# A change to a kernel

A Trainium2 kernel in raw Bass. Each change is traced through the code before it is run; then its result is given, and at the end why.

## The inputs

From the reference program:

~~~python
kernel_name = 'mk_gnn_resnorm_d1_gnn_r32_c59dbb'
_drawn_inputs = setup_inputs
def setup_inputs(seed: int=0):
    np.random.seed(seed)
    _w = jnp.asarray
    def _rec_inputs():
        import jax
        import jax.numpy as jnp
        _gk = jax.random.key(seed)
        x = -0.0003713 + 1 * jax.random.normal(jax.random.fold_in(_gk, 1), (3125, 256), jnp.float32)
        src = jax.random.randint(jax.random.fold_in(_gk, 2), (50000,), 0, 3125, jnp.int32)
        dst = jax.random.randint(jax.random.fold_in(_gk, 3), (50000,), 0, 3125, jnp.int32)
        _o = jnp.argsort(dst, stable=True)
        src = src[_o]
        dst = dst[_o]
        edge_type_8 = jax.random.randint(jax.random.fold_in(_gk, 12), (50000,), 0, 8, jnp.int32)
        return (x, src, dst, edge_type_8)
    x, src, dst, edge_type_8 = _rec_inputs()
    def _L0_gnn_setup():
        import jax, jax.numpy as jnp
        import numpy as np
        N, E = (50000, 25000)
        IN = HID = OUT = 256
        K = 3
        def _gcn_norm(edge_index, num_nodes):
            row, col = (edge_index[0], edge_index[1])
            deg = jax.ops.segment_sum(jnp.ones((edge_index.shape[1],), jnp.float32), col, num_segments=num_nodes)
            dis = jnp.where(deg > 0, jax.lax.rsqrt(jnp.maximum(deg, 1.0)), 0.0)
            return dis[row] * dis[col]
        def _tagconv(x, src, dst, norm, W, b):
            out = x @ W[0]
            h = x
            for k in range(1, K + 1):
                msg = norm[:, None] * h[src]
                h = jax.ops.segment_sum(msg, dst, num_segments=x.shape[0])
                out = out + h @ W[k]
            return out + b
        key = jax.random.key(seed)
        ks = jax.random.split(key, 9)
        s = 0.02
        return {'x': jax.random.normal(ks[0], (N, IN), dtype=jnp.float32), 'edge_index': jax.random.randint(ks[1], (2, E), 0, N, dtype=jnp.int32), 'edge_type': jax.random.randint(ks[2], (E,), 0, 8, dtype=jnp.int32), 'W1': jax.random.normal(ks[3], (K + 1, IN, HID), dtype=jnp.float32) * s, 'b1': jnp.zeros((HID,), dtype=jnp.float32), 'W2': jax.random.normal(ks[4], (K + 1, HID, HID), dtype=jnp.float32) * s, 'b2': jnp.zeros((HID,), dtype=jnp.float32), 'W3': jax.random.normal(ks[5], (K + 1, HID, OUT), dtype=jnp.float32) * s, 'b3': jnp.zeros((OUT,), dtype=jnp.float32)}
    _L0_gnn_all = _L0_gnn_setup()
    _L0_gnn_in = {k: v for k, v in _L0_gnn_all.items() if k in ('W1', 'b1', 'W2', 'b2', 'W3', 'b3')}
    del _L0_gnn_all
    return {'x': x, 'src': src, 'dst': dst, 'edge_type_8': edge_type_8, 'L0_gnn_W1': _L0_gnn_in['W1'], 'L0_gnn_b1': _L0_gnn_in['b1'], 'L0_gnn_W2': _L0_gnn_in['W2'], 'L0_gnn_b2': _L0_gnn_in['b2'], 'L0_gnn_W3': _L0_gnn_in['W3'], 'L0_gnn_b3': _L0_gnn_in['b3']}
def setup_inputs(seed=0):
    import zlib
    import numpy as np
    out = dict(_drawn_inputs(seed))
    spreads = {'L0_gnn_b1': (0.0, 0.544), 'L0_gnn_b2': (0.0, 0.1), 'L0_gnn_b3': (0.0, 0.1)}
    factors = {'L0_gnn_W1': 3.608}
    for name, (base, spread) in spreads.items():
        noise = np.random.default_rng([zlib.crc32(name.encode()), seed]).standard_normal(out[name].shape)
        drawn = base * np.exp(spread * noise) if base else spread * noise
        out[name] = jnp.asarray(drawn.astype(out[name].dtype))
    for name, factor in factors.items():
        out[name] = (out[name] * factor).astype(out[name].dtype)
    return out
~~~

## The kernel

This version passes the check below.

~~~python
from contextlib import ExitStack
import concourse.bass as bass
from concourse import mybir
P = 128
N = 3125
E = 50000
F = 256
NT = 25
NP = NT * P
TAIL = N - (NT - 1) * P
GW = 11
NG = 285
BG = 95
NQ = 3
KEYS = NT * GW
WIN = 256
GRAN = 16
NR = 8
SB_ = 6
NB = 4
RB = 4
SC = 2048.0
SV = 16.0
EPS = 1e-5
ALU = mybir.AluOpType
ACT = mybir.ActivationFunctionType
AX = mybir.AxisListType
F32 = mybir.dt.float32
F16 = mybir.dt.float16
F8 = mybir.dt.float8e4
I32 = mybir.dt.int32
I16 = mybir.dt.int16
def rows(t):
    return P if t < NT - 1 else TAIL
def schedule():
    out = [("T", 0, 0), ("T", 0, 1)]
    for t in range(NT):
        if t + 2 < NT:
            out.append(("T", 0, t + 2))
        out.append(("P", 0, 3, t))
    for L in range(3):
        for k in (2, 1, 0):
            for t in range(NT):
                out.append(("P", L, k, t))
                if k == 0 and L < 2:
                    if t >= 1:
                        out.append(("T", L + 1, t - 1))
                    if t >= 2:
                        out.append(("P", L + 1, 3, t - 2))
        if L < 2:
            out.append(("T", L + 1, NT - 1))
            out.append(("P", L + 1, 3, NT - 2))
            out.append(("P", L + 1, 3, NT - 1))
    return out
def bass_tag_gnn_layernorm(nc, x, table, heads, Ws, bs, out):
    SCHED = schedule()
    pe_no, v_no, t_no = {}, {}, {}
    for it in SCHED:
        if it[0] == "T":
            t_no[it[1:]] = len(t_no)
        else:
            pe_no[it[1:]] = len(pe_no)
            if it[2] > 0:
                v_no[it[1:]] = len(v_no)
    vbuf = {(L, k): (L + 3 - k) % 2 for L in range(3) for k in (3, 2, 1)}
    with ExitStack() as ctx:
        def sb(name, shape, dt):
            return ctx.enter_context(nc.sbuf_tensor(name, shape, dt))
        def ps(name, shape, dt):
            return ctx.enter_context(nc.psum_tensor(name, shape, dt))
        def sem(name):
            return ctx.enter_context(nc.semaphore(name))
        A8 = sb("A8", [P, NT, NP], F8)
        V = [sb(f"V{i}", [P, NT, 512], F16) for i in range(2)]
        gT = sb("gT", [P, NT, 2, 2, P], F16)
        Whl = sb("Whl", [P, 3, 2, 4, 512], F16)
        bb = sb("bb", [P, 3, F], F32)
        identf = sb("identf", [P, P], F32)
        iotaB = sb("iotaB", [P, P], F16)
        iotaK = sb("iotaK", [P, KEYS + 1], F16)
        ones16 = sb("ones16", [P, 2], F16)
        thr = sb("thr", [P, 2, NQ], F32)
        cnt = sb("cnt", [P, 4], F32)
        idx = sb("idx", [P, 4], I32)
        dg = sb("dg", [P, 8, NT], F32)
        cst = sb("cst", [P, 5, NT], F32)
        xr = sb("xr", [P, RB, F], F32)
        t1 = sb("t1", [P, RB, F], F32)
        t2 = sb("t2", [P, 2, F], F32)
        w = sb("w", [P, RB, F], F32)
        g = sb("g", [P, RB, F], F32)
        lnb = sb("lnb", [P, RB, 12], F32)
        epst = sb("epst", [P, 2], F32)
        Wraw = V[0][:, :, :].rearrange("p a b -> p (a b)")[:, 0:12288].bitcast(F32).rearrange(
            "p (l c k n) -> p l c k n", l=3, c=2, k=4)
        v1 = V[1][:, :, :].rearrange("p a b -> p (a b)")
        Wsc = v1[:, 0:4096].bitcast(F32).rearrange("p (m n) -> p m n", m=8)
        KB = v1[:, 4096:4096 + 2 * NQ * 4 * BG].bitcast(F32).rearrange("p (q m e) -> p q m e", q=NQ, m=4)
        oh = v1[:, 6400:6400 + NR * 404].rearrange("p (r e) -> p r e", r=NR)
        g1 = gT[:, :, :, :, :].rearrange("p a b c d -> p (a b c d)")
        H = g1[:, 0:6250].bitcast(I32)
        junk = g1[:, 6256:6256 + N]
        G = g1[:, 9472:9472 + 3072].bitcast(I32).rearrange("p (q s e) -> p q s e", q=NQ, s=2)
        tmi = w[:, 0:2, :]
        tmf = t1
        bank = [ps(f"pb{i}", [P, 512], F32) for i in range(8)]
        PB = bank[0:NB]
        TB = bank[NB:NB + 2]
        DG = bank[7]
        names = ("s_h s_w s_b s_cst s_cnt s_idx s_gat s_wk s_ki s_kt s_kb s_oh s_vis s_ev s_deg s_dg s_sq s_cs "
                 "s_whi s_wp s_x s_ps s_a1 s_d1 s_a2 s_v s_gx s_g s_tp s_th s_tl s_z s_ln s_sd s_o s_out s_dd").split()
        S = {n: sem(n) for n in names}
        s_xl = [sem(f"s_xl{i}") for i in range(RB)]
        s_ol = [sem(f"s_ol{i}") for i in range(RB)]
        s_gl = [sem(f"s_gl{i}") for i in range(NQ)]
        block = ctx.enter_context(nc.Block())
        def deg_after(t):
            return min(NG - 1, (P * (t + 1) - 1) // GW)
        @block.sync
        def _(sp):
            def store(t):
                sp.wait_ge(S["s_o"], t + 1)
                sp.dma_start(out[t * P:t * P + rows(t), :], g[0:rows(t), t % RB, :]).then_inc(s_ol[t % RB], 16)
            sp.dma_start(H[0:BG, :], heads.rearrange("(a n) -> a n", a=1).broadcast_to([BG, N])).then_inc(S["s_h"], 16)
            for L in range(3):
                for c in range(2):
                    sp.dma_start(Wraw[:, L, c, :, :], Ws[L][:, c * P:(c + 1) * P, :].rearrange("k f n -> f k n"))\
                      .then_inc(S["s_w"], 16)
            for L in range(3):
                sp.dma_start(bb[:, L, :], bs[L].rearrange("(a n) -> a n", a=1).broadcast_to([P, F])).then_inc(S["s_b"], 16)
            for i in range(2 * NT):
                t = i % NT
                if i >= RB:
                    if i - RB < NT:
                        sp.wait_ge(S["s_gx"], i - RB + 1)
                    else:
                        sp.wait_ge(S["s_z"], i - RB - NT + 1)
                sp.dma_start(xr[0:rows(t), i % RB, :], x[t * P:t * P + rows(t), :]).then_inc(s_xl[i % RB], 16)
                if i - NT - RB >= 0:
                    store(i - NT - RB)
            for t in range(NT - RB, NT):
                store(t)
            for i in range(RB):
                sp.wait_ge(s_ol[i], 16 * len(range(i, NT, RB)))
        @block.gpsimd
        def _(pool):
            pool.memset(identf[:, :], 0.0).then_inc(S["s_cst"], 1)
            pool.iota(thr[:, 0, :], pattern=[[GW * BG, NQ]], base=0, channel_multiplier=GW,
                      allow_small_or_imprecise_dtypes=True).then_inc(S["s_cst"], 1)
            pool.iota(thr[:, 1, :], pattern=[[GW * BG, NQ]], base=5, channel_multiplier=GW,
                      allow_small_or_imprecise_dtypes=True).then_inc(S["s_cst"], 1)
            pool.iota(iotaB[:, :], pattern=[[1, P]], base=0, channel_multiplier=0,
                      allow_small_or_imprecise_dtypes=True).then_inc(S["s_cst"], 1)
            pool.iota(iotaK[:, :], pattern=[[1, KEYS + 1]], base=-5, channel_multiplier=0,
                      allow_small_or_imprecise_dtypes=True).then_inc(S["s_cst"], 1)
            pool.memset(ones16[:, :], 1.0).then_inc(S["s_cst"], 1)
            pool.memset(epst[:, :], EPS).then_inc(S["s_cst"], 1)
            pool.memset(A8[:, :, (NG - 1) * GW:NP], 0.0).then_inc(S["s_cst"], 1)
            pool.wait_ge(S["s_cst"], 1)
            pool.affine_select(out=identf[:, :], in_=identf[:, :], compare_op=ALU.not_equal, fill=1.0, base=0,
                               pattern=[[-1, P]], channel_multiplier=1).then_inc(S["s_cst"], 1)
            for q in range(NQ):
                pool.wait_ge(S["s_idx"], q + 1)
                pool.indirect_dma_start(G[0:BG, q, :, :].rearrange("p s e -> p (s e)"), None, table[:, :],
                                        bass.IndirectOffsetOnAxis(ap=idx[0:BG, q:q + 1], axis=0)).then_inc(s_gl[q], 16)
            for L in range(3):
                raw = Wraw[:, L].rearrange("p c k n -> p (c k) n")
                sc = Wsc
                hl = Whl[:, L].rearrange("p c k n -> p (c k) n")
                if L == 0:
                    pool.wait_ge(S["s_w"], 96)
                else:
                    pool.wait_ge(S["s_wp"], 3 * L)
                pool.tensor_scalar(sc, raw, SV * SC, None, ALU.mult).then_inc(S["s_wp"], 1)
                pool.wait_ge(S["s_whi"], L + 1)
                pool.wait_ge(S["s_wp"], 3 * L + 1)
                pool.tensor_scalar(raw, hl[:, :, 0:F], SC, None, ALU.mult).then_inc(S["s_wp"], 1)
                pool.wait_ge(S["s_wp"], 3 * L + 2)
                pool.tensor_tensor(hl[:, :, F:512], sc, raw, ALU.subtract).then_inc(S["s_wp"], 1)
        @block.scalar
        def _(act):
            act.wait_ge(S["s_w"], 96)
            for L in range(3):
                act.activation(Whl[:, L].rearrange("p c k n -> p (c k) n")[:, :, 0:F],
                               Wraw[:, L].rearrange("p c k n -> p (c k) n"), ACT.Copy, scale=SV).then_inc(S["s_whi"], 1)
            act.wait_ge(S["s_cst"], 8)
            for gi in range(NG):
                n = min(GW, N - gi * GW)
                act.wait_ge(S["s_vis"], gi + 1)
                act.activation(A8[:, :, gi * GW:gi * GW + n],
                               bank[gi % SB_][:, 0:KEYS].rearrange("p (a w) -> p a w", w=GW)[:, :, 0:n],
                               ACT.Copy, saturate=False).then_inc(S["s_ev"], 1)
            act.wait_ge(S["s_dg"], 2)
            act.activation(dg[:, 2, :], dg[:, 1, :], ACT.Sqrt).then_inc(S["s_sq"], 1)
            act.wait_ge(S["s_cs"], 1)
            def g_first(t):
                r = rows(t)
                act.wait_ge(s_xl[t % RB], 16 * (t // RB + 1))
                if t >= RB:
                    act.wait_ge(S["s_tp"], t - RB + 1)
                act.activation(g[:, t % RB, :], xr[:, t % RB, :], ACT.Copy,
                               scale=cst[:, 2, t:t + 1]).then_inc(S["s_gx"], 1)
            g_first(0)
            g_first(1)
            g_first(2)
            for it in SCHED:
                if it[0] == "T":
                    _, L, t = it
                    j = t_no[(L, t)]
                    act.wait_ge(S["s_tp"], j + 1)
                    act.activation(gT[:, t, :, 0, :], TB[j % 2][:, 0:F].rearrange("p (c m) -> p c m", c=2),
                                   ACT.Copy, scale=1.0 / SC).then_inc(S["s_th"], 1)
                    if L == 0 and t + 3 < NT:
                        g_first(t + 3)
                    continue
                _, L, k, t = it
                e = pe_no[(L, k, t)]
                act.wait_ge(S["s_ps"], e + 1)
                if e >= RB:
                    act.wait_ge(S["s_d1"], e - RB + 1)
                lo = PB[e % NB][:, F:512]
                if k > 0:
                    sc = cst[:, 0, t:t + 1]
                elif L < 2:
                    sc = 1.0 / SV
                else:
                    sc = cst[:, 4, t:t + 1]
                act.activation(t1[:, e % RB, :], lo, ACT.Copy, scale=sc).then_inc(S["s_a1"], 1)
                if k > 0:
                    v = v_no[(L, k, t)]
                    act.wait_ge(S["s_d1"], e + 1)
                    act.activation(V[vbuf[(L, k)]][:, t, 0:F], w[:, e % RB, :], ACT.Copy,
                                   scale=1.0 / SC).then_inc(S["s_a2"], 1)
                elif L == 2:
                    act.wait_ge(S["s_ln"], t + 1)
                    act.activation(lnb[:, t % RB, 8:9], lnb[:, t % RB, 7:8], ACT.Sqrt,
                                   bias=epst[:, 0:1]).then_inc(S["s_sd"], 1)
        @block.tensor
        def _(pe):
            pe.wait_ge(S["s_cst"], 9)
            done = 0
            def degree(t):
                pe.wait_ge(S["s_ev"], deg_after(t) + 1)
                for a in range(NT):
                    mm = pe.matmul(DG[:, t:t + 1], A8[:, a, t * P:(t + 1) * P], ones16[:, 0:1],
                                   start=(a == 0), stop=(a == NT - 1))
                mm.then_inc(S["s_deg"], 1)
            for q in range(NQ):
                pe.wait_ge(S["s_ki"], q + 1)
                for m in range(4):
                    src = tmf[0:BG, 2 + m // 2, (m % 2) * P:(m % 2 + 1) * P]
                    mm = pe.transpose(bank[6][:, m * P:m * P + BG], src, identf[0:BG, 0:BG])
                mm.then_inc(S["s_kt"], 1)
                for gl in range(BG):
                    gi = q * BG + gl
                    if gi >= SB_:
                        pe.wait_ge(S["s_ev"], gi - SB_ + 1)
                    for k in range(2):
                        vis = 2 * gi + k
                        pe.wait_ge(S["s_oh"], vis + 1)
                        mm = pe.matmul(bank[gi % SB_][:, 0:KEYS], oh[:, vis % NR, 0:P],
                                       oh[:, vis % NR, P:P + KEYS], start=(k == 0), stop=(k == 1))
                    mm.then_inc(S["s_vis"], 1)
                    if done < NT - 1 and gi >= deg_after(done) + 5:
                        degree(done)
                        done += 1
            while done < NT:
                degree(done)
                done += 1
            pe.wait_ge(S["s_wp"], 9)
            for it in SCHED:
                if it[0] == "T":
                    _, L, t = it
                    j = t_no[(L, t)]
                    if L == 0:
                        pe.wait_ge(S["s_gx"], t + 1)
                    else:
                        pe.wait_ge(S["s_g"], j - NT + 1)
                    if j >= 2:
                        pe.wait_ge(S["s_tl"], j - 1)
                    for c in range(2):
                        mm = pe.transpose(TB[j % 2][:, c * P:(c + 1) * P], g[:, j % RB, c * P:(c + 1) * P],
                                          identf[:, :])
                    mm.then_inc(S["s_tp"], 1)
                    continue
                _, L, k, t = it
                e = pe_no[(L, k, t)]
                if e >= NB:
                    pe.wait_ge(S["s_d1"], e - NB + 1)
                if k == 3:
                    pe.wait_ge(S["s_tl"], t_no[(L, t)] + 1)
                acc = PB[e % NB]
                for c in range(2):
                    pe.matmul(acc[:, :], gT[:, t, c, 0, :], Whl[:, L, c, k, :], start=(c == 0), stop=False,
                              skip_group_check=True)
                    mm = pe.matmul(acc[:, F:512], gT[:, t, c, 1, :], Whl[:, L, c, k, 0:F], start=False,
                                   stop=(k == 3 and c == 1), skip_group_check=True)
                if k < 3:
                    src = V[vbuf[(L, k + 1)]]
                    for a in range(NT):
                        if t == 0:
                            pe.wait_ge(S["s_v"], v_no[(L, k + 1, a)] + 1)
                        mm = pe.matmul(acc[:, :], A8[:, a, t * P:(t + 1) * P], src[:, a, :], start=False,
                                       stop=(a == NT - 1), skip_group_check=True)
                mm.then_inc(S["s_ps"], 1)
        @block.vector
        def _(dve):
            H16 = H.bitcast(I16).rearrange("p (n two) -> p n two", two=2)[:, :, 0]
            dve.wait_ge(S["s_h"], 16)
            dve.wait_ge(S["s_cst"], 3)
            for q in range(NQ):
                dve.tensor_scalar(junk[0:BG, :], H16[0:BG, :], thr[0:BG, 0, q:q + 1], None, ALU.is_lt, ALU.add,
                                  accum_out=cnt[0:BG, q:q + 1]).then_inc(S["s_cnt"], 1)
                dve.wait_ge(S["s_cnt"], q + 1)
                dve.tensor_scalar(idx[0:BG, q:q + 1], cnt[0:BG, q:q + 1], -1.0, 0.0, ALU.add,
                                  ALU.max).then_inc(S["s_idx"], 1)
            kk = 0
            def link(ins):
                nonlocal kk
                kk += 1
                ins.then_inc(S["s_wk"], 1)
                dve.wait_ge(S["s_wk"], kk)
            dve.wait_ge(S["s_cst"], 9)
            for q in range(NQ):
                dve.wait_ge(s_gl[q], 16)
                s_, d_ = G[0:BG, q, 0, :], G[0:BG, q, 1, :]
                ai = w[0:BG, 0, :].bitcast(I32)
                bi = w[0:BG, 1, :].bitcast(I32)
                dl, sq = w[0:BG, 2, :], w[0:BG, 3, :]
                if q:
                    dve.wait_ge(S["s_kt"], q)
                link(dve.tensor_scalar(ai, s_, 7, None, ALU.logical_shift_right))
                link(dve.tensor_scalar(bi, s_, P - 1, None, ALU.bitwise_and))
                link(dve.tensor_copy(t1[0:BG, 3, :], bi))
                link(dve.tensor_scalar(dl, d_, thr[0:BG, 1, q:q + 1], None, ALU.subtract))
                link(dve.tensor_tensor(sq, dl, dl, ALU.mult))
                link(dve.tensor_scalar(t1[0:BG, 0, :], sq, 25.5, 1000.0, ALU.is_gt, ALU.mult))
                link(dve.scalar_tensor_tensor(t1[0:BG, 1, :], ai, float(GW), dl, ALU.mult, ALU.add))
                dve.tensor_tensor(t1[0:BG, 2, :], t1[0:BG, 0, :], t1[0:BG, 1, :], ALU.add).then_inc(S["s_ki"], 1)
                dve.wait_ge(S["s_kt"], q + 1)
                dve.tensor_copy(KB[:, q, :, :], bank[6][:, :].rearrange("p (m e) -> p m e", m=4)[:, :, 0:BG])\
                   .then_inc(S["s_kb"], 1)
                dve.wait_ge(S["s_kb"], q + 1)
                for gl in range(BG):
                    gi = q * BG + gl
                    for k in range(2):
                        vis = 2 * gi + k
                        if vis >= NR:
                            dve.wait_ge(S["s_vis"], (vis - NR) // 2 + 1)
                        dve.tensor_scalar(oh[:, vis % NR, 0:P], iotaB[:, :], KB[:, q, 2 + k, gl:gl + 1], None,
                                          ALU.is_equal)
                        dve.tensor_scalar(oh[:, vis % NR, P:P + KEYS], iotaK[:, 0:KEYS], KB[:, q, k, gl:gl + 1],
                                          None, ALU.is_equal).then_inc(S["s_oh"], 1)
            nd = 0
            def dl_(ins):
                nonlocal nd
                nd += 1
                ins.then_inc(S["s_dd"], 1)
                dve.wait_ge(S["s_dd"], nd)
            dve.wait_ge(S["s_deg"], NT)
            dve.tensor_copy(dg[:, 0, :], DG[:, 0:NT]).then_inc(S["s_dg"], 1)
            dve.wait_ge(S["s_dg"], 1)
            dve.tensor_scalar(dg[:, 1, :], dg[:, 0, :], 1.0, None, ALU.max).then_inc(S["s_dg"], 1)
            dve.wait_ge(S["s_dg"], 2)
            dl_(dve.reciprocal(dg[:, 3, :], dg[:, 1, :]))
            dl_(dve.tensor_scalar(dg[:, 4, :], dg[:, 0, :], 1.0, None, ALU.min))
            dl_(dve.tensor_tensor(cst[:, 0, :], dg[:, 3, :], dg[:, 4, :], ALU.mult))
            dl_(dve.tensor_scalar(cst[:, 1, :], cst[:, 0, :], SC, None, ALU.mult))
            dve.wait_ge(S["s_sq"], 1)
            dl_(dve.reciprocal(dg[:, 5, :], dg[:, 2, :]))
            dl_(dve.tensor_tensor(dg[:, 6, :], dg[:, 5, :], dg[:, 1, :], ALU.mult))
            dl_(dve.tensor_tensor(dg[:, 7, :], dg[:, 6, :], dg[:, 2, :], ALU.add))
            dl_(dve.tensor_scalar(cst[:, 2, :], dg[:, 7, :], 0.5 * SC, None, ALU.mult))
            dl_(dve.reciprocal(dg[:, 5, :], dg[:, 7, :]))
            dl_(dve.tensor_scalar(cst[:, 3, :], dg[:, 5, :], 2.0 / SV, None, ALU.mult))
            dve.tensor_scalar(cst[:, 4, :], dg[:, 5, :], 2.0 / (SV * SC), None, ALU.mult).then_inc(S["s_cs"], 1)
            dve.wait_ge(S["s_cs"], 1)
            dve.wait_ge(S["s_b"], 48)
            ng = 0
            for it in SCHED:
                if it[0] == "T":
                    _, L, t = it
                    j = t_no[(L, t)]
                    dve.wait_ge(S["s_th"], j + 1)
                    dve.scalar_tensor_tensor(gT[:, t, :, 1, :], gT[:, t, :, 0, :], -SC,
                                             TB[j % 2][:, 0:F].rearrange("p (c m) -> p c m", c=2),
                                             ALU.mult, ALU.add).then_inc(S["s_tl"], 1)
                    continue
                _, L, k, t = it
                e = pe_no[(L, k, t)]
                hi = PB[e % NB][:, 0:F]
                we = w[:, e % RB, :]
                if k > 0:
                    dve.wait_ge(S["s_a1"], e + 1)
                    v = v_no[(L, k, t)]
                    vb = V[vbuf[(L, k)]]
                    dve.scalar_tensor_tensor(we, hi, cst[:, 1, t:t + 1], t1[:, e % RB, :], ALU.mult,
                                             ALU.add).then_inc(S["s_d1"], 1)
                    dve.wait_ge(S["s_a2"], v + 1)
                    dve.scalar_tensor_tensor(vb[:, t, F:512], vb[:, t, 0:F], -SC, we, ALU.mult,
                                             ALU.add).then_inc(S["s_v"], 1)
                elif L < 2:
                    j = t_no[(L + 1, t)]
                    dve.wait_ge(S["s_a1"], e + 1)
                    dl_(dve.scalar_tensor_tensor(t2[:, t % 2, :], bb[:, L, :], cst[:, 2, t:t + 1],
                                                 t1[:, e % RB, :], ALU.mult, ALU.add))
                    dve.scalar_tensor_tensor(we, hi, SC / SV, t2[:, t % 2, :], ALU.mult,
                                             ALU.add).then_inc(S["s_d1"], 1)
                    dve.wait_ge(S["s_d1"], e + 1)
                    dve.wait_ge(S["s_tp"], j - RB + 1)
                    dve.tensor_scalar(g[:, j % RB, :], we, 0.0, None, ALU.max).then_inc(S["s_g"], 1)
                else:
                    i = NT + t
                    dve.wait_ge(s_xl[i % RB], 16 * (i // RB + 1))
                    r = rows(t)
                    dve.tensor_tensor(t2[:, t % 2, :], xr[:, i % RB, :], bb[:, 2, :], ALU.add).then_inc(S["s_z"], 1)
                    dve.wait_ge(S["s_a1"], e + 1)
                    dve.scalar_tensor_tensor(we, hi, cst[:, 3, t:t + 1], t1[:, e % RB, :], ALU.mult,
                                             ALU.add).then_inc(S["s_d1"], 1)
                    dve.wait_ge(S["s_d1"], e + 1)
                    dve.wait_ge(S["s_z"], t + 1)
                    dl_(dve.tensor_tensor(we, we, t2[:, t % 2, :], ALU.add))
                    ln = lnb[:, t % RB, :]
                    dl_(dve.bn_stats(ln[:, 0:6], we))
                    dve.bn_aggr(ln[:, 6:8], ln[:, 0:6]).then_inc(S["s_ln"], 1)
                    dve.wait_ge(S["s_sd"], t + 1)
                    dl_(dve.reciprocal(ln[:, 9:10], ln[:, 8:9]))
                    if t >= RB:
                        dve.wait_ge(s_ol[t % RB], 16 * (t // RB))
                    dve.tensor_scalar(g[:, t % RB, :], we, ln[:, 6:7], ln[:, 9:10], ALU.subtract,
                                      ALU.mult).then_inc(S["s_o"], 1)
def kernel(**inputs):
    import numpy as _np
    import concourse.bacc as _bacc
    from concourse import mybir as _mybir
    from concourse.bass_utils import run_bass_kernel_spmd as _run
    nc = _bacc.Bacc("TRN2", target_bir_lowering=False, num_devices=1)
    src = _np.asarray(inputs["src"])
    dst = _np.asarray(inputs["dst"])
    pad = _np.full(WIN, -1, _np.int32)
    srcp = _np.concatenate([src, pad])
    dstp = _np.concatenate([dst, pad])
    at = _np.arange(0, E, GRAN)[:, None] + _np.arange(WIN)[None, :]
    arrays = {"x": _np.ascontiguousarray(inputs["x"]),
              "table": _np.ascontiguousarray(_np.concatenate([srcp[at], dstp[at]], axis=1)),
              "heads": _np.ascontiguousarray(dst[::GRAN])}
    for i in (1, 2, 3):
        arrays[f"W{i}"] = _np.ascontiguousarray(inputs[f"L0_gnn_W{i}"])
        arrays[f"b{i}"] = _np.ascontiguousarray(inputs[f"L0_gnn_b{i}"])
    ap = {k: nc.dram_tensor("in_" + k, v.shape, _mybir.dt.from_np(v.dtype), kind="ExternalInput").ap()
          for k, v in arrays.items()}
    out = nc.dram_tensor("out_0", (N, F), _mybir.dt.float32, kind="ExternalOutput").ap()
    bass_tag_gnn_layernorm(nc, ap["x"], ap["table"], ap["heads"], [ap["W1"], ap["W2"], ap["W3"]],
                           [ap["b1"], ap["b2"], ap["b3"]], out)
    r = _run(nc, [{"in_" + k: v for k, v in arrays.items()}], core_ids=[0])
    return r.results[0]["out_0"]
~~~

## The check

Each version is built for the chip and then run in the instruction-level simulator with its race detector on. The run must end, and the outputs must be finite and agree with the reference within bounds. A version can fail by a data race, a semaphore race, a deadlock, NaN or inf, wrong values, a read of memory that it has not written, or a refusal by the build. The simulator fills memory that was never written with NaN and refuses most reads of bytes that still belong to an earlier tile.

## Change 1, to the kernel above

~~~diff
--- before.py
+++ after.py
@@ -22,6 +22,12 @@
 SC = 2048.0
 SV = 16.0
 EPS = 1e-5
+NCH = -(-E // P)
+PT = 9
+LOW = 2.0 ** -10
+HIGH = 60000.0
+AMAX = 87.5
+NAM = 125
 ALU = mybir.AluOpType
 ACT = mybir.ActivationFunctionType
 AX = mybir.AxisListType
@@ -30,6 +36,7 @@
 F8 = mybir.dt.float8e4
 I32 = mybir.dt.int32
 I16 = mybir.dt.int16
+U8 = mybir.dt.uint8
 def rows(t):
     return P if t < NT - 1 else TAIL
 def schedule():
@@ -52,7 +59,175 @@
             out.append(("P", L + 1, 3, NT - 2))
             out.append(("P", L + 1, 3, NT - 1))
     return out
-def bass_tag_gnn_layernorm(nc, x, table, heads, Ws, bs, out):
+def general_path(nc, x, edges, Ws, bb, vd, out, A8, bank, cst, dg, w, g, lnb, identf, onesf, S, s_msg):
+    line = []
+    region = A8[:, :, :].rearrange("p a b -> p (a b)")
+    at = [0]
+    def take(n, dt=F32):
+        v = region[:, at[0]:at[0] + 4 * n].bitcast(dt)
+        at[0] += 4 * n
+        return v
+    gTs = take(2 * NP).rearrange("p (c n) -> p c n", c=2)
+    Wf = take(2048).rearrange("p (c k n) -> p c k n", c=2, k=4)
+    iot = take(PT * P)
+    oh = take(PT * P)
+    msg = take(F)
+    srcI = take(NCH, I32)
+    dstI = take(NCH, I32)
+    dstF = take(NCH)
+    tmI = take(NCH, I32)
+    dhi = take(NCH)
+    dlo = take(NCH)
+    sm = take(16)
+    smi = take(4, I32)
+    def op(name, fn, inc=1):
+        line.append((name, fn, inc))
+    def loop(fns, lp):
+        line.append(("loop", fns, lp))
+    op("sp", lambda e: e.sem_inc(S["s_turn"], 1), 0)
+    op("sp", lambda e: e.dma_start(srcI, edges[0, :, :]), 16)
+    op("sp", lambda e: e.dma_start(dstI, edges[1, :, :]), 16)
+    op("pool", lambda e: e.iota(iot, pattern=[[1, PT * P]], base=0, channel_multiplier=0,
+                                allow_small_or_imprecise_dtypes=True))
+    op("dve", lambda e: e.tensor_copy(dstF, dstI))
+    op("dve", lambda e: e.tensor_scalar(tmI, dstI, 7, None, ALU.logical_shift_right))
+    op("dve", lambda e: e.tensor_copy(dhi, tmI))
+    op("dve", lambda e: e.tensor_scalar(tmI, dstI, P - 1, None, ALU.bitwise_and))
+    op("dve", lambda e: e.tensor_copy(dlo, tmI))
+    op("dve", lambda e: e.memset(oh, 0.0))
+    DG = bank[7]
+    op("pe", lambda e: e.matmul(DG[:, 0:NT], oh[:, 0:P], oh[:, 0:NT], start=True, stop=False, skip_group_check=True))
+    loops = [0]
+    def deg_dve(e, i, n0):
+        e.wait_ge(S["s_ld"], i + n0)
+        e.tensor_scalar(oh[:, 0:P], iot[:, 0:P], dlo[:, bass.ds(i, 1)], None, ALU.is_equal)
+        e.tensor_scalar(oh[:, P:P + NT], iot[:, 0:NT], dhi[:, bass.ds(i, 1)], None,
+                        ALU.is_equal).then_inc(S["s_lp"], 1)
+    def deg_pe(e, i, n0):
+        e.wait_ge(S["s_lp"], i + n0 + 1)
+        e.matmul(DG[:, 0:NT], oh[:, 0:P], oh[:, P:P + NT], start=False, stop=False,
+                 skip_group_check=True).then_inc(S["s_ld"], 1)
+    loop({"dve": deg_dve, "pe": deg_pe}, 0)
+    op("dve", lambda e: e.tensor_copy(dg[:, 0, :], DG[:, 0:NT]))
+    op("dve", lambda e: e.tensor_scalar(dg[:, 1, :], dg[:, 0, :], 1.0, None, ALU.max))
+    op("act", lambda e: e.activation(dg[:, 2, :], dg[:, 1, :], ACT.Sqrt))
+    op("dve", lambda e: e.reciprocal(dg[:, 3, :], dg[:, 1, :]))
+    op("dve", lambda e: e.tensor_scalar(dg[:, 4, :], dg[:, 0, :], 1.0, None, ALU.min))
+    op("dve", lambda e: e.tensor_tensor(cst[:, 0, :], dg[:, 3, :], dg[:, 4, :], ALU.mult))
+    op("dve", lambda e: e.reciprocal(dg[:, 5, :], dg[:, 2, :]))
+    op("dve", lambda e: e.tensor_tensor(dg[:, 6, :], dg[:, 5, :], dg[:, 1, :], ALU.mult))
+    op("dve", lambda e: e.tensor_tensor(dg[:, 7, :], dg[:, 6, :], dg[:, 2, :], ALU.add))
+    op("dve", lambda e: e.tensor_scalar(cst[:, 2, :], dg[:, 7, :], 0.5, None, ALU.mult))
+    op("dve", lambda e: e.reciprocal(cst[:, 3, :], cst[:, 2, :]))
+    wt, wu = w[:, 0, :], w[:, 1, :]
+    gt, xt = g[:, 0, :], g[:, 1, :]
+    def turned(t):
+        for c in range(2):
+            op("pe", lambda e, c=c: e.transpose(bank[6][:, c * P:(c + 1) * P], gt[:, c * P:(c + 1) * P],
+                                                identf[:, :]))
+        op("dve", lambda e: e.tensor_copy(gTs[:, :, t * P:(t + 1) * P],
+                                          bank[6][:, 0:F].rearrange("p (c m) -> p c m", c=2)))
+    def project(L, k, t, acc, first):
+        for c in range(2):
+            op("pe", lambda e, c=c: e.matmul(acc, gTs[:, c, t * P:(t + 1) * P], Wf[:, c, k, :],
+                                             start=(first and c == 0), stop=False, skip_group_check=True))
+    def v_out(t, acc, b):
+        op("dve", lambda e: e.tensor_scalar(wt, acc, cst[:, 0, t:t + 1], None, ALU.mult))
+        op("sp", lambda e: e.dma_start(vd[b][t * P:(t + 1) * P, :], wt), 16)
+    op("dve", lambda e: e.memset(xt, 0.0))
+    for t in range(NT):
+        op("sp", lambda e, t=t: e.dma_start(xt[0:rows(t), :], x[t * P:t * P + rows(t), :]), 16)
+        op("dve", lambda e, t=t: e.tensor_scalar(gt, xt, cst[:, 2, t:t + 1], None, ALU.mult))
+        turned(t)
+    for L in range(3):
+        for c in range(2):
+            op("sp", lambda e, L=L, c=c: e.dma_start(
+                Wf[:, c, :, :], Ws[L][:, c * P:(c + 1) * P, :].rearrange("k f n -> f k n")), 16)
+        for t in range(NT):
+            acc = bank[0][:, 0:F]
+            project(L, 3, t, acc, True)
+            v_out(t, acc, 1)
+        for k in (2, 1, 0):
+            for q in range(NQ):
+                tiles = list(range(q * PT, min(NT, (q + 1) * PT)))
+                accs = {t: bank[(t - q * PT) // 2][:, F * ((t - q * PT) % 2):F * ((t - q * PT) % 2) + F]
+                        for t in tiles}
+                for t in tiles:
+                    project(L, k, t, accs[t], (t - q * PT) % 2 == 0)
+                loops[0] += 1
+                def hop_dve(e, i, n0, q=q):
+                    e.wait_ge(S["s_ld"], i + n0)
+                    e.tensor_copy(smi[:, 0:1], srcI[:, bass.ds(i, 1)])
+                    e.tensor_scalar(sm[:, 0:1], dstF[:, bass.ds(i, 1)], float(-q * PT * P), None,
+                                    ALU.add).then_inc(S["s_lp"], 1)
+                    e.wait_ge(S["s_lp"], 2 * i + n0 + n0 - NCH + 1)
+                    e.tensor_scalar(oh, iot, sm[:, 0:1], None, ALU.is_equal).then_inc(S["s_lp"], 1)
+                def hop_pool(e, i, n0, ms=s_msg[loops[0] - 1], src=vd[(k + 1) % 2 if k < 2 else 1]):
+                    e.wait_ge(S["s_lp"], 2 * i + n0 + n0 - NCH + 1)
+                    e.sem_inc(S["s_pl"], 1)
+                    e.indirect_dma_start(msg, None, src[:, :],
+                                         bass.IndirectOffsetOnAxis(ap=smi[:, 0:1], axis=0)).then_inc(ms, 16)
+                def hop_pe(e, i, n0, ms=s_msg[loops[0] - 1], tiles=tiles, accs=accs):
+                    e.wait_ge(S["s_lp"], 2 * i + n0 + n0 - NCH + 2)
+                    e.wait_ge(ms, i * 16 + 16)
+                    for n, t in enumerate(tiles):
+                        mm = e.matmul(accs[t], oh[:, n * P:(n + 1) * P], msg, start=False, stop=False,
+                                      skip_group_check=True)
+                    mm.then_inc(S["s_ld"], 1)
+                loop({"dve": hop_dve, "pool": hop_pool, "pe": hop_pe}, loops[0])
+                for t in tiles:
+                    acc = accs[t]
+                    if k > 0:
+                        v_out(t, acc, k % 2)
+                        continue
+                    if L < 2:
+                        op("dve", lambda e, L=L, t=t: e.tensor_scalar(wt, bb[:, L, :], cst[:, 2, t:t + 1], None,
+                                                                      ALU.mult))
+                        op("dve", lambda e, acc=acc: e.tensor_tensor(wu, acc, wt, ALU.add))
+                        op("dve", lambda e: e.tensor_scalar(gt, wu, 0.0, None, ALU.max))
+                        turned(t)
+                        continue
+                    op("sp", lambda e, t=t: e.dma_start(xt[0:rows(t), :], x[t * P:t * P + rows(t), :]), 16)
+                    op("dve", lambda e, t=t, acc=acc: e.scalar_tensor_tensor(wt, acc, cst[:, 3, t:t + 1],
+                                                                             bb[:, 2, :], ALU.mult, ALU.add))
+                    op("dve", lambda e: e.tensor_tensor(wu, wt, xt, ALU.add))
+                    ln = lnb[:, 0, :]
+                    op("dve", lambda e: e.bn_stats(ln[:, 0:6], wu))
+                    op("dve", lambda e: e.bn_aggr(ln[:, 6:8], ln[:, 0:6]))
+                    op("dve", lambda e: e.tensor_scalar(ln[:, 7:8], ln[:, 7:8], EPS, None, ALU.add))
+                    op("act", lambda e: e.activation(ln[:, 8:9], ln[:, 7:8], ACT.Sqrt))
+                    op("dve", lambda e: e.reciprocal(ln[:, 9:10], ln[:, 8:9]))
+                    op("dve", lambda e: e.scalar_tensor_tensor(ln[:, 10:11], ln[:, 9:10], ln[:, 7:8], ln[:, 8:9],
+                                                               ALU.mult, ALU.add))
+                    op("dve", lambda e: e.reciprocal(ln[:, 11:12], ln[:, 10:11]))
+                    op("dve", lambda e: e.tensor_scalar(ln[:, 9:10], ln[:, 11:12], 2.0, None, ALU.mult))
+                    op("dve", lambda e: e.tensor_scalar(gt, wu, ln[:, 6:7], ln[:, 9:10], ALU.subtract, ALU.mult))
+                    op("sp", lambda e, t=t: e.dma_start(out[t * P:t * P + rows(t), :], gt[0:rows(t), :]), 16)
+    def run(eng, name):
+        turn = 0
+        for n, (who, fn, inc) in enumerate(line):
+            if n == 0:
+                if name == who:
+                    fn(eng)
+                turn = 1
+                continue
+            if who == "loop":
+                if name in fn:
+                    eng.wait_ge(S["s_turn"], turn)
+                    with eng.Fori(0, NCH) as i:
+                        fn[name](eng, i, inc * NCH)
+                    if name == "pe":
+                        eng.wait_ge(S["s_ld"], (inc + 1) * NCH)
+                        eng.sem_inc(S["s_turn"], 1)
+                turn += 1
+                continue
+            if who == name:
+                eng.wait_ge(S["s_turn"], turn)
+                fn(eng).then_inc(S["s_turn"], inc)
+            turn += inc
+        eng.wait_ge(S["s_turn"], turn)
+    return run
+def bass_tag_gnn_layernorm(nc, x, table, heads, edges, Ws, bs, vd, out):
     SCHED = schedule()
     pe_no, v_no, t_no = {}, {}, {}
     for it in SCHED:
@@ -91,6 +266,12 @@
         g = sb("g", [P, RB, F], F32)
         lnb = sb("lnb", [P, RB, 12], F32)
         epst = sb("epst", [P, 2], F32)
+        stat = sb("stat", [P, 12 * NT + 3], F32)
+        ast = sb("ast", [P, NAM], F32)
+        chk = sb("chk", [P, 40], F32)
+        want = sb("want", [1, 4], F32)
+        flag = sb("flag", [1, 2], I32)
+        onesf = sb("onesf", [P, 2], F32)
         Wraw = V[0][:, :, :].rearrange("p a b -> p (a b)")[:, 0:12288].bitcast(F32).rearrange(
             "p (l c k n) -> p l c k n", l=3, c=2, k=4)
         v1 = V[1][:, :, :].rearrange("p a b -> p (a b)")
@@ -108,12 +289,19 @@
         TB = bank[NB:NB + 2]
         DG = bank[7]
         names = ("s_h s_w s_b s_cst s_cnt s_idx s_gat s_wk s_ki s_kt s_kb s_oh s_vis s_ev s_deg s_dg s_sq s_cs "
-                 "s_whi s_wp s_x s_ps s_a1 s_d1 s_a2 s_v s_gx s_g s_tp s_th s_tl s_z s_ln s_sd s_o s_out s_dd").split()
+                 "s_whi s_wp s_x s_ps s_a1 s_d1 s_a2 s_v s_gx s_g s_tp s_th s_tl s_z s_ln s_sd s_o s_dd s_st s_ck s_pk s_flag s_turn s_lp s_ld s_pl").split()
         S = {n: sem(n) for n in names}
         s_xl = [sem(f"s_xl{i}") for i in range(RB)]
         s_ol = [sem(f"s_ol{i}") for i in range(RB)]
+        s_msg = [sem(f"s_msg{i}") for i in range(9 * NQ)]
         s_gl = [sem(f"s_gl{i}") for i in range(NQ)]
         block = ctx.enter_context(nc.Block())
+        general = general_path(nc, x, edges, Ws, bb, vd, out, A8, bank, cst, dg, w, g, lnb, identf, onesf, S, s_msg)
+        def ending(eng, name):
+            eng.wait_ge(S["s_flag"], 1)
+            bad = eng.value_load(flag[0:1, 0:1], min_val=0, max_val=1)
+            with eng.If(bad != 0):
+                general(eng, name)
         def deg_after(t):
             return min(NG - 1, (P * (t + 1) - 1) // GW)
         @block.sync
@@ -142,6 +330,7 @@
                 store(t)
             for i in range(RB):
                 sp.wait_ge(s_ol[i], 16 * len(range(i, NT, RB)))
+            ending(sp, "sp")
         @block.gpsimd
         def _(pool):
             pool.memset(identf[:, :], 0.0).then_inc(S["s_cst"], 1)
@@ -155,6 +344,10 @@
                       allow_small_or_imprecise_dtypes=True).then_inc(S["s_cst"], 1)
             pool.memset(ones16[:, :], 1.0).then_inc(S["s_cst"], 1)
             pool.memset(epst[:, :], EPS).then_inc(S["s_cst"], 1)
+            pool.memset(want[:, 0:1], float(E)).then_inc(S["s_cst"], 1)
+            pool.memset(want[:, 1:2], 0.0).then_inc(S["s_cst"], 1)
+            pool.memset(want[:, 2:3], 15.0).then_inc(S["s_cst"], 1)
+            pool.memset(onesf[:, :], 1.0).then_inc(S["s_cst"], 1)
             pool.memset(A8[:, :, (NG - 1) * GW:NP], 0.0).then_inc(S["s_cst"], 1)
             pool.wait_ge(S["s_cst"], 1)
             pool.affine_select(out=identf[:, :], in_=identf[:, :], compare_op=ALU.not_equal, fill=1.0, base=0,
@@ -177,13 +370,14 @@
                 pool.tensor_scalar(raw, hl[:, :, 0:F], SC, None, ALU.mult).then_inc(S["s_wp"], 1)
                 pool.wait_ge(S["s_wp"], 3 * L + 2)
                 pool.tensor_tensor(hl[:, :, F:512], sc, raw, ALU.subtract).then_inc(S["s_wp"], 1)
+            ending(pool, "pool")
         @block.scalar
         def _(act):
             act.wait_ge(S["s_w"], 96)
             for L in range(3):
                 act.activation(Whl[:, L].rearrange("p c k n -> p (c k) n")[:, :, 0:F],
                                Wraw[:, L].rearrange("p c k n -> p (c k) n"), ACT.Copy, scale=SV).then_inc(S["s_whi"], 1)
-            act.wait_ge(S["s_cst"], 8)
+            act.wait_ge(S["s_cst"], 12)
             for gi in range(NG):
                 n = min(GW, N - gi * GW)
                 act.wait_ge(S["s_vis"], gi + 1)
@@ -233,11 +427,11 @@
                                    scale=1.0 / SC).then_inc(S["s_a2"], 1)
                 elif L == 2:
                     act.wait_ge(S["s_ln"], t + 1)
-                    act.activation(lnb[:, t % RB, 8:9], lnb[:, t % RB, 7:8], ACT.Sqrt,
-                                   bias=epst[:, 0:1]).then_inc(S["s_sd"], 1)
+                    act.activation(lnb[:, t % RB, 8:9], lnb[:, t % RB, 7:8], ACT.Sqrt).then_inc(S["s_sd"], 1)
+            ending(act, "act")
         @block.tensor
         def _(pe):
-            pe.wait_ge(S["s_cst"], 9)
+            pe.wait_ge(S["s_cst"], 13)
             done = 0
             def degree(t):
                 pe.wait_ge(S["s_ev"], deg_after(t) + 1)
@@ -303,6 +497,15 @@
                         mm = pe.matmul(acc[:, :], A8[:, a, t * P:(t + 1) * P], src[:, a, :], start=False,
                                        stop=(a == NT - 1), skip_group_check=True)
                 mm.then_inc(S["s_ps"], 1)
+                if (L, k, t) == (2, 0, 14):
+                    pe.wait_ge(S["s_ck"], 1)
+                    pe.transpose(bank[7][0:15, 0:P], chk[:, 0:15], identf[:, :]).then_inc(S["s_pk"], 1)
+                if (L, k, t) == (2, 0, 16):
+                    pe.wait_ge(S["s_ck"], 2)
+                    pe.matmul(bank[7][0:1, 128:130], onesf[:, 0:1], chk[:, 15:17], start=True, stop=True)
+                    pe.matmul(bank[7][0:1, 130:131], onesf[0:15, 0:1], chk[0:15, 21:22], start=True,
+                              stop=True).then_inc(S["s_pk"], 1)
+            ending(pe, "pe")
         @block.vector
         def _(dve):
             H16 = H.bitcast(I16).rearrange("p (n two) -> p n two", two=2)[:, :, 0]
@@ -320,7 +523,7 @@
                 kk += 1
                 ins.then_inc(S["s_wk"], 1)
                 dve.wait_ge(S["s_wk"], kk)
-            dve.wait_ge(S["s_cst"], 9)
+            dve.wait_ge(S["s_cst"], 13)
             for q in range(NQ):
                 dve.wait_ge(s_gl[q], 16)
                 s_, d_ = G[0:BG, q, 0, :], G[0:BG, q, 1, :]
@@ -376,7 +579,32 @@
             dve.tensor_scalar(cst[:, 4, :], dg[:, 5, :], 2.0 / (SV * SC), None, ALU.mult).then_inc(S["s_cs"], 1)
             dve.wait_ge(S["s_cs"], 1)
             dve.wait_ge(S["s_b"], 48)
-            ng = 0
+            nst = nam = 0
+            dve.wait_ge(S["s_whi"], 3)
+            for L in range(3):
+                dve.tensor_reduce(stat[:, 12 * NT + L:12 * NT + L + 1],
+                                  Whl[:, L].rearrange("p c k n -> p (c k) n")[:, :, 0:F], AX.XY, ALU.max,
+                                  apply_absolute_value=True).then_inc(S["s_st"], 1)
+                nst += 1
+            def verdict():
+                assert nam == NAM
+                dve.wait_ge(S["s_st"], nst)
+                dl_(dve.tensor_reduce(chk[:, 0:12], stat[:, 0:12 * NT].rearrange("p (m t) -> p m t", t=NT), AX.X,
+                                      ALU.max))
+                dl_(dve.tensor_copy(chk[:, 12:15], stat[:, 12 * NT:12 * NT + 3]))
+                dl_(dve.tensor_reduce(chk[:, 15:16], dg[:, 0, :], AX.X, ALU.add))
+                dl_(dve.tensor_reduce(chk[:, 17:18], ast[:, :], AX.X, ALU.max))
+                dve.tensor_scalar(chk[:, 16:17], chk[:, 17:18], AMAX, None, ALU.is_ge).then_inc(S["s_ck"], 1)
+                dve.wait_ge(S["s_pk"], 1)
+                dl_(dve.tensor_reduce(chk[0:15, 18:19], bank[7][0:15, 0:P], AX.X, ALU.max))
+                dl_(dve.tensor_scalar(chk[0:15, 19:20], chk[0:15, 18:19], LOW, None, ALU.is_ge))
+                dl_(dve.tensor_scalar(chk[0:15, 20:21], chk[0:15, 18:19], HIGH, None, ALU.is_le))
+                dve.tensor_tensor(chk[0:15, 21:22], chk[0:15, 19:20], chk[0:15, 20:21],
+                                  ALU.mult).then_inc(S["s_ck"], 1)
+                dve.wait_ge(S["s_pk"], 2)
+                dl_(dve.tensor_copy(chk[0:1, 24:27], bank[7][0:1, 128:131]))
+                dl_(dve.tensor_tensor(chk[0:1, 28:31], chk[0:1, 24:27], want[:, 0:3], ALU.not_equal))
+                dve.tensor_reduce(flag[:, 0:1], chk[0:1, 28:31], AX.X, ALU.max).then_inc(S["s_flag"], 1)
             for it in SCHED:
                 if it[0] == "T":
                     _, L, t = it
@@ -385,6 +613,9 @@
                     dve.scalar_tensor_tensor(gT[:, t, :, 1, :], gT[:, t, :, 0, :], -SC,
                                              TB[j % 2][:, 0:F].rearrange("p (c m) -> p c m", c=2),
                                              ALU.mult, ALU.add).then_inc(S["s_tl"], 1)
+                    dve.tensor_reduce(stat[:, 9 * NT + j:9 * NT + j + 1], gT[:, t, :, 0, :], AX.XY, ALU.max,
+                                      apply_absolute_value=True).then_inc(S["s_st"], 1)
+                    nst += 1
                     continue
                 _, L, k, t = it
                 e = pe_no[(L, k, t)]
@@ -399,6 +630,15 @@
                     dve.wait_ge(S["s_a2"], v + 1)
                     dve.scalar_tensor_tensor(vb[:, t, F:512], vb[:, t, 0:F], -SC, we, ALU.mult,
                                              ALU.add).then_inc(S["s_v"], 1)
+                    dve.tensor_reduce(stat[:, v:v + 1], vb[:, t, 0:F], AX.X, ALU.max,
+                                      apply_absolute_value=True).then_inc(S["s_st"], 1)
+                    nst += 1
+                    if k < 3 and nam < NAM:
+                        a_, i_ = nam // 5, nam % 5
+                        dve.tensor_reduce(ast[:, nam:nam + 1], A8[:, a_, 640 * i_:640 * i_ + 640].bitcast(U8), AX.X,
+                                          ALU.max).then_inc(S["s_st"], 1)
+                        nam += 1
+                        nst += 1
                 elif L < 2:
                     j = t_no[(L + 1, t)]
                     dve.wait_ge(S["s_a1"], e + 1)
@@ -411,6 +651,8 @@
                     dve.tensor_scalar(g[:, j % RB, :], we, 0.0, None, ALU.max).then_inc(S["s_g"], 1)
                 else:
                     i = NT + t
+                    if t == 12:
+                        verdict()
                     dve.wait_ge(s_xl[i % RB], 16 * (i // RB + 1))
                     r = rows(t)
                     dve.tensor_tensor(t2[:, t % 2, :], xr[:, i % RB, :], bb[:, 2, :], ALU.add).then_inc(S["s_z"], 1)
@@ -422,13 +664,18 @@
                     dl_(dve.tensor_tensor(we, we, t2[:, t % 2, :], ALU.add))
                     ln = lnb[:, t % RB, :]
                     dl_(dve.bn_stats(ln[:, 0:6], we))
-                    dve.bn_aggr(ln[:, 6:8], ln[:, 0:6]).then_inc(S["s_ln"], 1)
+                    dl_(dve.bn_aggr(ln[:, 6:8], ln[:, 0:6]))
+                    dve.tensor_scalar(ln[:, 7:8], ln[:, 7:8], EPS, None, ALU.add).then_inc(S["s_ln"], 1)
                     dve.wait_ge(S["s_sd"], t + 1)
                     dl_(dve.reciprocal(ln[:, 9:10], ln[:, 8:9]))
+                    dl_(dve.scalar_tensor_tensor(ln[:, 10:11], ln[:, 9:10], ln[:, 7:8], ln[:, 8:9], ALU.mult, ALU.add))
+                    dl_(dve.reciprocal(ln[:, 11:12], ln[:, 10:11]))
+                    dl_(dve.tensor_scalar(ln[:, 9:10], ln[:, 11:12], 2.0, None, ALU.mult))
                     if t >= RB:
                         dve.wait_ge(s_ol[t % RB], 16 * (t // RB))
                     dve.tensor_scalar(g[:, t % RB, :], we, ln[:, 6:7], ln[:, 9:10], ALU.subtract,
                                       ALU.mult).then_inc(S["s_o"], 1)
+            ending(dve, "dve")
 def kernel(**inputs):
     import numpy as _np
     import concourse.bacc as _bacc
@@ -443,6 +690,8 @@
     at = _np.arange(0, E, GRAN)[:, None] + _np.arange(WIN)[None, :]
     arrays = {"x": _np.ascontiguousarray(inputs["x"]),
               "table": _np.ascontiguousarray(_np.concatenate([srcp[at], dstp[at]], axis=1)),
+              "edges": _np.ascontiguousarray(_np.stack([_np.concatenate([src, _np.zeros(NCH * P - E, _np.int32)]),
+                                                        dstp[:NCH * P]]).reshape(2, P, NCH)),
               "heads": _np.ascontiguousarray(dst[::GRAN])}
     for i in (1, 2, 3):
         arrays[f"W{i}"] = _np.ascontiguousarray(inputs[f"L0_gnn_W{i}"])
@@ -450,7 +699,8 @@
     ap = {k: nc.dram_tensor("in_" + k, v.shape, _mybir.dt.from_np(v.dtype), kind="ExternalInput").ap()
           for k, v in arrays.items()}
     out = nc.dram_tensor("out_0", (N, F), _mybir.dt.float32, kind="ExternalOutput").ap()
-    bass_tag_gnn_layernorm(nc, ap["x"], ap["table"], ap["heads"], [ap["W1"], ap["W2"], ap["W3"]],
-                           [ap["b1"], ap["b2"], ap["b3"]], out)
+    vd = [nc.dram_tensor(f"vd{i}", (NP, F), _mybir.dt.float32, kind="Internal").ap() for i in range(2)]
+    bass_tag_gnn_layernorm(nc, ap["x"], ap["table"], ap["heads"], ap["edges"], [ap["W1"], ap["W2"], ap["W3"]],
+                           [ap["b1"], ap["b2"], ap["b3"]], vd, out)
     r = _run(nc, [{"in_" + k: v for k, v in arrays.items()}], core_ids=[0])
     return r.results[0]["out_0"]
~~~

### Trace

1. The diff, hunk by hunk.
 - Constants `NCH`=391, `PT`=9, `LOW`, `HIGH`, `AMAX`, `NAM`=125, dtype `U8`.
 - New `general_path`: views over `A8`, banks 0 to 7, semaphores `s_turn s_lp s_ld s_pl s_msg`, DRAM `vd`.
 - New SBUF `stat ast chk want flag onesf`; new semaphores; `ending` on every engine.
 - Pool: four more memsets on `s_cst`; the waits 8 and 9 become 12 and 13.
 - ACT: the last Sqrt loses `bias=epst`.
 - PE: a transpose of `chk` into `bank[7]` after item (2,0,14), and two matmuls there after (2,0,16), on `s_ck` and `s_pk`.
 - DVE: reductions into `stat` and `ast`, the function `verdict()` called at `t == 12` of the last group, and a longer LayerNorm chain.
 - Host: array `edges`, internal DRAM `vd`.

2. Space. The large tensors are A8 80000 B, V 51200, gT 25600, Whl 24576, bb 3072 and xr/t1/w/g/t2 18432; with the small ones the old total is near 205760 B per partition. The additions are `stat` 303*4=1212, `ast` 500, `chk` 160, `want` 16, `flag` 8 and `onesf` 8, about 1904 B. The sum, near 207664 B, stays under the roughly 208 KiB (212992 B) that the Trainium skill's SBUF page gives as usable. The margin is about 5300 B. Semaphores: about 45 names plus 4+4+27+3, below the 256 on the core, of which some are reserved.

3. Does the `s_cst` renumbering match? Pool issues identf, four iotas, ones16 and epst (7), three `want` memsets (10), `onesf` (11), the A8 memset (12), `affine_select` (13). ACT's 12 covers the A8 memset; 13 on PE and DVE covers the identity, `want` and `onesf`. DVE's early wait of 3 still needs only the `thr` iotas, which kept positions 2 and 3. Closed.

4. Are the new reductions' inputs written? The `Whl` reduction follows `dve.wait_ge(S["s_whi"], 3)`, and the three ACT activations write that hi half. The `vb[:, t, 0:F]` reduction follows `dve.wait_ge(S["s_a2"], v + 1)`. The `gT` hi reduction follows `s_th` at j+1. `A8` is complete by then, since DVE has passed `s_deg` at NT, which follows every `s_ev`. Columns of `stat`: v runs 0 to 224 (9*25), j adds 225 to 299, L adds 300 to 302, so all 303 are filled.

5. Can a reduction be overtaken by a later ACT write of the same tile? ACT's next write of `gT[:, t, :, 0, :]` waits for `s_tp` of the next layer, whose transpose waits for `s_g`, incremented by a later DVE instruction. The skill calls the VectorE queue strict FIFO. The V buffer is rewritten by ACT only after a later `s_d1`. No loose access shows here.

6. `ast` count: the branch `k < 3 and nam < NAM` sits under k>0, so k=2 and k=1, 50 visits a layer. 125 are reached halfway through layer 2's hops, before `verdict()`. `assert nam == NAM` holds when DVE is traced.

7. LayerNorm: `bn_aggr` passes through `dl_`, then `ln[:, 7:8]` gets EPS and `s_ln`; ACT takes Sqrt into column 8; reciprocal to 9; var/s + s in 10; 2/(that) in 9. This is a Newton step of 1/sqrt. Columns 8 to 11 fit in 12. Closed.

8. Now the `verdict()` handshake. DVE at (2,0,12) calls it as the first act of that item, before that item's `s_d1`. Inside, DVE increments `s_ck` to 1, then `dve.wait_ge(S["s_pk"], 1)`, then `s_ck` to 2, then `dve.wait_ge(S["s_pk"], 2)`. PE gives `s_pk` 1 after (2,0,14) and 2 after (2,0,16). Can PE reach those items while DVE stands at item 12?

9. Item numbers. For L=2, k=0, `schedule()` adds no "T" and no next-layer item, so e runs consecutively: let e(12)=E0, then e(14)=E0+2, e(15)=E0+3, e(16)=E0+4. Each "P" item increments `s_d1` exactly once, in all three DVE branches. When DVE enters `verdict()` it has done items 0 to E0-1, so `s_d1` can reach E0 and no more.

10. PE's guard: `if e >= NB: pe.wait_ge(S["s_d1"], e - NB + 1)` with NB=4.
 - Item 14: needs E0-1. Met. PE runs it, waits for `s_ck` 1 (given), transposes, `s_pk`=1.
 - Item 15: needs E0. Met exactly.
 - Item 16: needs E0+4-4+1 = E0+1. This is item 12's own `s_d1`.

 Item 12's `s_d1` comes from `dve.scalar_tensor_tensor(we, hi, cst[:, 3, t:t + 1], ...)`, which stands after `verdict()` in the same in-order stream.

11. Does anything else raise `s_pk` or `s_d1`? `s_pk` is incremented only in the two PE blocks, and the second follows item 16's matmuls. `s_d1` is incremented only on DVE. So PE waits at item 16 for `s_d1` ≥ E0+1, DVE waits in `verdict()` for `s_pk` ≥ 2, and each holds what the other needs. ACT is no way out: it produces `s_a1` for items up to 15 and then waits for `s_ps` of item 16. The cycle rests on counts only, so timing does not change it.

12. Remaining places. The general path is entered only if `flag` is nonzero, and `flag` is never computed, so `ending` holds every engine that reaches it at `s_flag`. Bank 7 after the degrees: DG was copied to `dg` long before the new transpose, ordered through DVE and `s_ck`. The transpose output of 15 partitions and 128 columns is legal fp32 in one bank.

13. Weighing: the forms inside `general_path` carry some chance of a build refusal, which the printed lines do not settle. The cross wait of steps 8 to 11 is certain on every schedule and lies ahead of any output check. No earlier race or unwritten read was found. The forecast is a hang between PE at item (2,0,16) and DVE at (2,0,12).

Verdict before the run: it deadlocks (chance of passing: 3 in 100).

### Result

The version deadlocked.

~~~text
DeadlockException: Deadlock detected!
simulate(): machine quiescent with 46 timeline(s) still parked — deadlock:
  core 0 I-13172: parked on SemWait { wait: SyncWait { sync_type: semaphore, id: 123, ant_name: Some("s_d1"), wait_mode: sem_ge_imm, wait_value: Some(288), wait_reg: None }, receive_overhead_ns: 29 }
  core 0 I-13189: 
~~~

## Trying a fix

Step 10 found it. The message's `s_d1` wait for 288 fits PE's guard at (2,0,16): e = 291, and 291 - 4 + 1 = 288, with E0 = 287. The second entry is cut. The second check block must stand behind an item that item 12 does not gate.

~~~diff
--- before.py
+++ after.py
@@ -501,5 +501,5 @@
                     pe.wait_ge(S["s_ck"], 1)
                     pe.transpose(bank[7][0:15, 0:P], chk[:, 0:15], identf[:, :]).then_inc(S["s_pk"], 1)
-                if (L, k, t) == (2, 0, 16):
+                if (L, k, t) == (2, 0, 15):
                     pe.wait_ge(S["s_ck"], 2)
                     pe.matmul(bank[7][0:1, 128:130], onesf[:, 0:1], chk[:, 15:17], start=True, stop=True)
~~~

Item 15 has e = 290 and needs `s_d1` at 287, which items 0 to 286 supply before `verdict()`. PE then waits for `s_ck` 2, which needs only `s_pk` 1 from behind item 14, so both waits close. Bank 7 keeps its handshakes and no count or space changes. The risk left is behind the hang: `value_load`, the `If` blocks, or a nonzero `flag` that opens the never-run general path. Chance of passing: 82 in 100.

The patched version passed the check.

The run confirms that the handshake now ends and that the outputs agree. It does not show which value `flag` took, so `general_path` stays unproven, and nothing was run on a chip. The patch cures the cycle and drops no part of the change. Item 15's guard is met exactly, with no slack, and DVE still stands in `verdict()` until PE has passed item 15. Splitting `verdict()` over several DVE items would ease both.

## Why change 1 failed

The rule comes from the code: an in-order stream may not wait for work that needs its own later increment. The guard `pe.wait_ge(S["s_d1"], e - NB + 1)` stands in the passing kernel too; what protected it there is that DVE waited on no PE item that far ahead.

The cycle is of semaphore counts alone, so a chip would hang too (not run).

The trace in hindsight. Steps 8 to 11 decided it, and their counts for items 14 to 16 hold.

Step 1 is false in "banks 0 to 7": `general_path` uses banks 0 to 4, 6 and 7, never 5.

Step 11 is false in "it produces `s_a1` for items up to 15 and then waits for `s_ps` of item 16": in the last group ACT runs `act.wait_ge(S["s_ln"], t + 1)` after each `s_a1`, so it stops at item 12 waiting for `s_ln` 13, which DVE gives after `verdict()`. The cycle is unchanged.

The results settle step 13's doubt about a build refusal: the failing version was built and simulated, and the patched version passed. The failing version never entered the general path.

To carry over. When a block with a cross-engine round trip is put inside an in-order loop, compare how many items the other engine must advance with how many its buffer guard allows before this engine's next increment.
